# Overlapping the second layer's output projection, residual statistics and normalisation with the tail of the edge aggregation

A Trainium2 kernel in raw Bass, reviewed for correctness before it was run.

## The reference

~~~python
import numpy as np
import jax
import jax.numpy as jnp
def _softmax(x, axis=-1):
    return jax.nn.softmax(x, axis=axis)
def _gelu(x):
    return jax.nn.gelu(x, approximate=True)
def _silu(x):
    return jax.nn.silu(x)
def _sigmoid(x):
    return jax.nn.sigmoid(x)
def _layernorm(x, axis=-1, eps=1e-05):
    m = jnp.mean(x, axis=axis, keepdims=True)
    v = jnp.var(x, axis=axis, keepdims=True)
    return (x - m) / jnp.sqrt(v + eps)
def _scatter_add(tgt, idx, src, axis=0):
    return tgt.at[idx].add(src)
def _segment_sum(src, seg, n):
    return jax.ops.segment_sum(src, seg, n)
kernel_name = 'mk_gnn_resnorm_d2_gnn_r8_118ed0'
def setup_inputs(seed: int=0):
    np.random.seed(seed)
    _w = jnp.asarray
    def _rec_inputs():
        import jax
        import jax.numpy as jnp
        _gk = jax.random.key(seed)
        x = -0.0002117 + 1 * jax.random.normal(jax.random.fold_in(_gk, 1), (6250, 256), jnp.float32)
        _s = jax.random.randint(jax.random.fold_in(_gk, 2), (50000,), 0, 6250, jnp.int32)
        _d = jax.random.randint(jax.random.fold_in(_gk, 3), (50000,), 0, 6250, jnp.int32)
        _loop = jnp.arange(6250, dtype=jnp.int32)
        src = jnp.concatenate([_s, _d, _loop])
        dst = jnp.concatenate([_d, _s, _loop])
        _o = jnp.argsort(dst, stable=True)
        src = src[_o]
        dst = dst[_o]
        edge_weight = jax.random.uniform(jax.random.fold_in(_gk, 13), (106250,), jnp.float32, 0.0, 0.999998)
        edge_weight_n2 = jax.random.uniform(jax.random.fold_in(_gk, 14), (106250,), jnp.float32, 0.0, 0.999998)
        return (x, src, dst, edge_weight, edge_weight_n2)
    x, src, dst, edge_weight, edge_weight_n2 = _rec_inputs()
    def _L0_gnn_setup():
        import jax, jax.numpy as jnp
        import numpy as np
        N_NODES = 12500
        N_EDGES = 100000
        DIM = 256
        EPS = 1e-05
        key = jax.random.key(seed)
        ks = jax.random.split(key, 12)
        H = DIM
        s = 1.0 / np.sqrt(H)
        s2 = 1.0 / np.sqrt(2 * H)
        return {'feat': jax.random.normal(ks[0], (N_NODES, DIM), dtype=jnp.float32), 'src': jax.random.randint(ks[1], (N_EDGES,), 0, N_NODES, dtype=jnp.int32), 'dst': jax.random.randint(ks[2], (N_EDGES,), 0, N_NODES, dtype=jnp.int32), 'iw': jax.random.uniform(ks[3], (N_EDGES,), dtype=jnp.float32), 'ow': jax.random.uniform(ks[4], (N_EDGES,), dtype=jnp.float32), 'gamma': jnp.ones((DIM,), jnp.float32), 'beta': jnp.zeros((DIM,), jnp.float32), 'W_in': jax.random.uniform(ks[5], (H, H), jnp.float32, -s, s), 'b_in': jax.random.uniform(ks[6], (H,), jnp.float32, -s, s), 'W_out': jax.random.uniform(ks[7], (H, H), jnp.float32, -s, s), 'b_out': jax.random.uniform(ks[8], (H,), jnp.float32, -s, s), 'W_x2i': jax.random.uniform(ks[9], (2 * H, 2 * H), jnp.float32, -s2, s2), 'b_x2i': jax.random.uniform(ks[10], (2 * H,), jnp.float32, -s2, s2), 'W_h2h': jax.random.uniform(ks[11], (H, 2 * H), jnp.float32, -s, s)}
    _L0_gnn_all = _L0_gnn_setup()
    _L0_gnn_in = {k: v for k, v in _L0_gnn_all.items() if k in ('gamma', 'beta', 'W_in', 'b_in', 'W_out', 'b_out', 'W_x2i', 'b_x2i', 'W_h2h')}
    del _L0_gnn_all
    def _L1_gnn_setup():
        import jax, jax.numpy as jnp
        import numpy as np
        N = 12500
        E = 400000
        F_IN = 256
        F_OUT = 256
        def _spmm(edge_index, edge_weight, x, n):
            dst, src = (edge_index[0], edge_index[1])
            msg = edge_weight[:, None] * x[src]
            return jax.ops.segment_sum(msg, dst, num_segments=n)
        key = jax.random.key(seed)
        k1, k2, k3, k4, k5 = jax.random.split(key, 5)
        feature = jax.random.normal(k1, (N, F_IN), dtype=jnp.float32)
        edge_index = jax.random.randint(k2, (2, E), 0, N)
        edge_weight = jax.random.uniform(k3, (E,), dtype=jnp.float32)
        stdv = 1.0 / np.sqrt(F_OUT)
        weight = jax.random.uniform(k4, (F_IN, F_OUT), dtype=jnp.float32, minval=-stdv, maxval=stdv)
        bias = jax.random.uniform(k5, (F_OUT,), dtype=jnp.float32, minval=-stdv, maxval=stdv)
        return {'feature': feature, 'edge_weight': edge_weight, 'weight': weight, 'bias': bias, 'edge_index': edge_index, 'mode': 2}
    _L1_gnn_all = _L1_gnn_setup()
    _L1_gnn_in = {k: v for k, v in _L1_gnn_all.items() if k in ('weight', 'bias')}
    del _L1_gnn_all
    return {'x': x, 'src': src, 'dst': dst, 'edge_weight': edge_weight, 'edge_weight_n2': edge_weight_n2, 'L0_gnn_gamma': _L0_gnn_in['gamma'], 'L0_gnn_beta': _L0_gnn_in['beta'], 'L0_gnn_W_in': _L0_gnn_in['W_in'], 'L0_gnn_b_in': _L0_gnn_in['b_in'], 'L0_gnn_W_out': _L0_gnn_in['W_out'], 'L0_gnn_b_out': _L0_gnn_in['b_out'], 'L0_gnn_W_x2i': _L0_gnn_in['W_x2i'], 'L0_gnn_b_x2i': _L0_gnn_in['b_x2i'], 'L0_gnn_W_h2h': _L0_gnn_in['W_h2h'], 'L1_gnn_weight': _L1_gnn_in['weight'], 'L1_gnn_bias': _L1_gnn_in['bias']}
def reference(x, src, dst, edge_weight, edge_weight_n2, L0_gnn_gamma, L0_gnn_beta, L0_gnn_W_in, L0_gnn_b_in, L0_gnn_W_out, L0_gnn_b_out, L0_gnn_W_x2i, L0_gnn_b_x2i, L0_gnn_W_h2h, L1_gnn_weight, L1_gnn_bias):
    import jax
    import jax.numpy as jnp
    def _L0_gnn_ref(feat, src, dst, iw, ow, gamma, beta, W_in, b_in, W_out, b_out, W_x2i, b_x2i, W_h2h):
        import jax, jax.numpy as jnp
        import numpy as np
        N_NODES = 12500
        N_EDGES = 100000
        DIM = 256
        EPS = 1e-05
        N = feat.shape[0]
        num_steps = 1
        mean = jnp.mean(feat, axis=0)
        var = jnp.var(feat, axis=0)
        h = (feat - mean) * jax.lax.rsqrt(var + EPS) * gamma + beta
        for _ in range(num_steps):
            feat_in = h @ W_in + b_in
            feat_out = h @ W_out + b_out
            a_in = jax.ops.segment_sum(feat_in[src] * iw[:, None], dst, num_segments=N)
            a_out = jax.ops.segment_sum(feat_out[dst] * ow[:, None], src, num_segments=N)
            a = jnp.concatenate((a_in, a_out), axis=1)
            xi = a @ W_x2i + b_x2i
            hh = h @ W_h2h
            i_i, i_n = jnp.split(xi, 2, axis=1)
            h_i, h_n = jnp.split(hh, 2, axis=1)
            input_gate = jax.nn.sigmoid(i_i + h_i)
            new_gate = jnp.tanh(i_n + h_n)
            h = new_gate + input_gate * (h - new_gate)
        return h
    def _L1_gnn_ref(feature, edge_weight, weight, bias, edge_index, mode):
        import jax, jax.numpy as jnp
        import numpy as np
        N = 12500
        E = 400000
        F_IN = 256
        F_OUT = 256
        def _spmm(edge_index, edge_weight, x, n):
            dst, src = (edge_index[0], edge_index[1])
            msg = edge_weight[:, None] * x[src]
            return jax.ops.segment_sum(msg, dst, num_segments=n)
        if mode in (1, 2):
            feature = feature - jnp.mean(feature, axis=0, keepdims=True)
        if mode == 2:
            std = jnp.std(feature, axis=0, ddof=1) + 0.0001
            feature = feature / std
        support = _spmm(edge_index, edge_weight, feature, feature.shape[0])
        output = support @ weight
        return output + bias
    edge_index = jnp.stack([src, dst])
    x = _layernorm(x + _L0_gnn_ref(x, src, dst, edge_weight, edge_weight_n2, L0_gnn_gamma, L0_gnn_beta, L0_gnn_W_in, L0_gnn_b_in, L0_gnn_W_out, L0_gnn_b_out, L0_gnn_W_x2i, L0_gnn_b_x2i, L0_gnn_W_h2h), axis=-1)
    x = _layernorm(x + _L1_gnn_ref(x, edge_weight, L1_gnn_weight, L1_gnn_bias, edge_index, 2), axis=-1)
    return x
_drawn_inputs = setup_inputs
def setup_inputs(seed=0):
    import zlib
    import numpy as np
    out = dict(_drawn_inputs(seed))
    spreads = {'L0_gnn_gamma': (1.0, 0.2), 'L0_gnn_beta': (0.0, 0.1)}
    factors = {'L0_gnn_b_x2i': 8.0}
    for name, (base, spread) in spreads.items():
        noise = np.random.default_rng([zlib.crc32(name.encode()), seed]).standard_normal(out[name].shape)
        drawn = base * np.exp(spread * noise) if base else spread * noise
        out[name] = jnp.asarray(drawn.astype(out[name].dtype))
    for name, factor in factors.items():
        out[name] = (out[name] * factor).astype(out[name].dtype)
    return out
~~~

## The kernel before

This version passed the check below.

Parts that the change does not touch are left out, as marked.

~~~python
import concourse.bass as bass
import concourse.mybir as mybir
from contextlib import ExitStack
P = 128
N, D, E = 6250, 256, 106250
NT = -(-N // P)
NTP = NT + 1
FULL = N // P
TAIL = N - FULL * P
CPG = 4
GE = CPG * P
NG = -(-(E // GE + NT) // 8) * 8
NG_PLAIN = -(-(-(-E // GE)) // 8) * 8
NC = NG * CPG
NM = NG_PLAIN * CPG
NX = NC - NM
UR = 256
NU = E // UR + NT
RW = 4
SUMS = 258
MW = 260
MROWS = NU * UR + NG * GE - E
SPAN = 6
SPANS = FULL // SPAN
FIRST = 20
GATES = 3
RING = 4
LAST_ROWS = 11
LAST_HOTS = 6
LAST_SUMS = 3
NCH = -(-(E // P + NT) // (4 * CPG)) * 4 * CPG
DEST_BITS = 10
EPS = 1e-5
F32 = mybir.dt.float32
I32 = mybir.dt.int32
ALU = mybir.AluOpType
ACT = mybir.ActivationFunctionType
AX = mybir.AxisListType
class Chain:
    def __init__(self, engine, semaphore, base=0):
        self.engine, self.semaphore, self.base, self.n = engine, semaphore, base, 0
    def __call__(self, instruction):
        instruction.then_inc(self.semaphore, 1)
        self.n += 1
        self.engine.wait_ge(self.semaphore, self.base + self.n)
def need(engine, semaphore, value):
    if not isinstance(value, int) or value > 0:
        engine.wait_ge(semaphore, value)
def is_tile(t):
    return not isinstance(t, int) or 0 <= t < NT
def over_tiles(engine, step, after=0, lag=1, turn=2):
    peeled = -(-lag // turn)
    for t in range(turn * peeled):
        step(t, t % turn)
    with engine.Fori(peeled, FULL // turn) as i:
        for s in range(turn):
            step(turn * i + s, s)
    for t in range(FULL, FULL + 1 + after):
        step(t, t % turn)
def gnn_program(nc, x, src, dst, edge_weight, edge_weight_n2, gamma, beta, w_in, b_in, w_out, b_out,
                w_x2i, b_x2i, w_h2h, w_l1, b_l1, out):
    ctx = ExitStack()
    with ctx:
        def sb(name, shape, dt=F32):
            return ctx.enter_context(nc.sbuf_tensor(name, shape, dt))
        def dram(name, shape, dt=F32):
            return nc.dram_tensor(name, shape, dt, kind="Internal").ap()
        class Semaphores(dict):
            def __missing__(self, name):
                self[name] = ctx.enter_context(nc.semaphore(name))
                return self[name]
        S = Semaphores()
        const_rows = dram("const_rows", [2, 2 * D])
# ... lines 74 to 78 left out
        gate_rows = dram("gate_rows", [NT * P, 3 * D])
        node_a = sb("node_a", [P, NTP, D])
        node_c = sb("node_c", [P, NTP, MW])
        X_AT = RING * CPG * MW + 2 * NC
        work = sb("work", [P, X_AT + 4160])
        def area(at, shape, dt=F32):
            n = 1
            for d in shape:
                n *= d
            v = work[:, at:at + n]
            if len(shape) == 2:
                v = v.rearrange("p (a b) -> p a b", b=shape[1])
            elif len(shape) == 3:
                v = v.rearrange("p (a b c) -> p a b c", b=shape[1], c=shape[2])
            return v if dt == F32 else v.bitcast(dt)
        flat_c = node_c[:, :, :].rearrange("p t d -> p (t d)")
        def part_c(k, n=1):
            return flat_c[:, k * NC:(k + n) * NC]
        win, mask, scan, rank, half_win, half_unit, upper_half, win_b = (part_c(k) for k in range(8))
        mask_i, scan_i = mask.bitcast(I32), scan.bitcast(I32)
# ... lines 99 to 108 left out
        slot, src_id = slot_f.bitcast(I32), src_f.bitcast(I32)
        raw_si, raw_di = area(0, [NC], I32), area(NC, [NC], I32)
        raw_place = slot_f
        raw = [area(2 * NC, [NC]), half_unit, area(X_AT - 2 * NC, [NC]), area(X_AT - NC, [NC])]
        carried = columns[:, 4 * D + 3 * NC:4 * D + 7 * NC].rearrange("p (c k) -> p c k", k=RW)
        back = columns[:, 0:4 * NU].rearrange("p (c k) -> p c k", k=2)
        wx = sb("wx", [P, 4, 2 * D])
        wh = sb("wh", [P, 2, 2 * D])
        back_id = wh[:, :, :].rearrange("p k n -> p (k n)").bitcast(I32)[:, 0:2 * NU]
        w1 = sb("w1", [P, 2, D])
        gamma_b, beta_b, b1_b = sb("gamma_b", [P, D]), sb("beta_b", [P, D]), sb("b1_b", [P, D])
        bias_b = sb("bias_b", [P, 4 * D])
# ... lines 121 to 124 left out
        ident, ones, upper = sb("ident", [P, P]), sb("ones", [P, P]), sb("upper", [P, P])
        iota = sb("iota", [P, P])
        iota_w = sb("iota_w", [P, NTP])
        iota_u = flat_c[:, 12 * NC:12 * NC + NU]
# ... lines 129 to 137 left out
        endcol_c, spare_col = sb("endcol_c", [P, 1]), sb("spare_col", [P, 1])
        chunk_wins = sb("chunk_wins", [1, NCH // 4], I32)
        two_dests = sb("two_dests", [1, NU // 2], I32)
        dlow, dhigh = sb("dlow", [P, 2]), sb("dhigh", [P, 2])
# ... lines 142 to 151 left out
        stage = sb("stage", [P, RING, CPG], I32)
        bn6, mv, rstd = sb("bn6", [P, 2, 6]), sb("mv", [P, 4, 2]), sb("rstd", [P, 4, 1])
        mv_all, rstd_all = kept[:, 0:2 * NT].rearrange("p (t k) -> p t k", k=2), kept[:, 2 * NT:3 * NT]
        big = area(0, [RING, CPG, MW])
        hot_at = RING * CPG * MW
        hot = area(hot_at, [2, CPG, P])
        hot_b = [area(hot_at + 1024 + k * GE, [CPG, P]) for k in range(2)] + [v.rearrange("p (a b) -> p a b", b=P) for v in (bio_b, bx_b)]
        hot_w = area(hot_at + 1024, [2, CPG, P])
        hot_ahead = area(hot_at + 4928, [GE])
        tab = area(hot_at + 2048, [2, D])
        place_b = area(hot_at + 2560, [2, GE])
        extra = hot_at + 3584
        cx, cg, ct = (area(extra + a, [n]) for a, n in ((0, D), (D, 3 * D), (4 * D, D)))
        pair = area(hot_at + 2048, [RING, 4, MW])
        gates_in = columns[:, 8 * D:8 * D + GATES * 4 * D].rearrange("p (k n) -> p k n", k=GATES)
        ub, gb = area(2048, [2, 2 * D]), area(3072, [2, 2 * D])
        st = area(hot_at, [2, 4, P])
        node_rows = area(hot_at + 2048, [2, D])
        result = area(0, [2 * RING, D])
        xn, hn = area(hot_at + 1024, [2, D]), area(hot_at + 1536, [2, D])
        shifted = area(hot_at + 1024, [2, 2 * D])
        mean_t = area(hot_at + 2048, [2, P])
        last_hot = [hot[:, k, :, :] for k in range(2)] + [area(hot_at + 2304 + k * GE, [CPG, P]) for k in range(LAST_HOTS - 2)]
        last_rows = [big[:, k, :, 0:D] for k in range(RING)] + [area(hot_at + 2304 + (LAST_HOTS - 2) * GE, [CPG, D])] + [
            columns[:, 4 * NU + k * CPG * D:4 * NU + (k + 1) * CPG * D].rearrange("p (j d) -> p j d", d=D)
            for k in range(LAST_ROWS - RING - 1)]
        xs, xt = area(X_AT, [RING, 2 * D]), area(X_AT + 3904, [D])
        shift_t, bio_t, w_t = area(X_AT + 2048, [2, P]), area(X_AT + 2304, [4, P]), area(X_AT + 2880, [8, P])
        const_row = xs[0:1, 2:4, :]
        in_sums = node_a[:, :, :].rearrange("p t d -> p (t d)").rearrange("p (k n) -> p k n", k=2)
        low_tiles = NTP // 2
        in_w_row = flat_c[0:1, low_tiles * MW:low_tiles * MW + NTP * P]
        in_w = sb("in_w", [P, NT])
        neg_mean = in_w
        const_b = area(0, [2, 2 * D])
        def hot_flat(h):
            return hot[:, h, :, :].rearrange("p a b -> p (a b)")
        def halves(v):
            return v.rearrange("p (k n) -> p k n", k=2)
        def bank(name, n=1):
            return ctx.enter_context(nc.psum_tensor(name, [P, n * 2 * D], F32))
# ... lines 193 to 196 left out
        numbers_in, numbers_out, rows_out = banks67[:, NM:NM + P], ps[5][:, 0:P], ps[5][:, P:P + 1]
        def tile_of(table, t, d=D):
            return table[:, bass.ds(t, 1), 0:d].rearrange("p o d -> p (o d)")
        def row_view(v):
            return v.rearrange("(o n) -> o n", o=1)
        edges = ((src, raw_si, "ends_loaded"), (dst, raw_di, "ends_loaded"),
                 (edge_weight, raw[2], "weight_loaded"), (edge_weight_n2, raw[3], "weight_loaded"))
        PLAIN, ALL = NG_PLAIN // RING, NG // RING
        PAIRS = NU // 2
        def pairs_of(g):
            done = [(n * PAIRS + RING * (PLAIN - FIRST) - 1) // (RING * (PLAIN - FIRST)) for n in (g - RING * FIRST, g + 1 - RING * FIRST)]
            return list(range(max(done[0], 0), min(done[1], PAIRS)))
        PACKED = NTP // 2
        LOW_BITS, WIN_BITS = 13, 6
        RANKED = 14
        CLEARED = 2 * NTP // 5
        BASES_T = 5
        LAST = NCH // CPG
        LAST_TURNS = LAST // RING
        LOADS_W = 11 * 16
        STATS = FULL // 2 + 1
        SUMMED = FULL // (2 * RING)
        SQUARED = SUMMED + 1 + FULL // 4
        SHIFTS = SQUARED + 5
        XPAIRS = FULL // 2
        X_SHIFT = 1 + XPAIRS // RING
        PREP = RANKED
        BATCHES = -(-NT // RING)
        def batch(b):
            return range(b * RING, min((b + 1) * RING, NT))
        block = ctx.enter_context(nc.Block())
        @block.sync
        def _(sp):
            sp.wait_ge(S["pads_set"], 1)
            full2 = (E - P * GE) // GE
            even = full2 // 16 * 16
            for a, to, loaded in edges:
                v = to.rearrange("p (h q) -> p h q", h=2)
                rows = a[0:(P + full2) * GE].rearrange("(g q) -> g q", q=GE)
                sp.dma_start(v[:, 0, :], rows[0:P, :]).then_inc(S[loaded], 16)
                sp.dma_start(v[0:even, 1, :], rows[P:P + even, :]).then_inc(S[loaded], 16)
            sp.wait_ge(S["flagged"], 1)
            general = nc.sync.value_load(flag[0:1, 0:1], min_val=0, max_val=1)
            with sp.If(general):
                sp.wait_ge(S["re_empty"], 1)
                for g in range(NG // 16):
                    sp.dma_start(records[g * 16 * GE:(g + 1) * 16 * GE, :].rearrange("(p q) k -> p (q k)", p=P),
# ... lines 244 to 284 left out
            def out_turn(i, first=False):
                for s in range(RING):
                    out_loads(RING * i + s, s)
                    if first and s == 1:
                        sp.wait_ge(S["slots_ready"], 1)
                        sp.dma_start(in_w_row.rearrange("p (k d) -> p k d", d=D),
# ... lines 291 to 338 left out
            def x1_store(k, n=SPAN):
                sp.wait_ge(S["x1_made"], k * SPAN + n)
                sp.dma_start(x1_table[bass.ds(k * (SPAN * P), n * P), :].rearrange("(t p) d -> p t d", p=P),
                             node_c[:, bass.ds(k * SPAN, n), 0:D]).then_inc(S["x1_stored"], 16)
            for t in range(3 * SPAN):
                gates_load(t, t % GATES)
# ... lines 345 to 355 left out
            for b in range(BATCHES):
                t, r = b * RING, b % 2 * RING
                sp.wait_ge(S["result"], b + 1)
                if b < BATCHES - 1:
                    sp.dma_start(out[t * P:(t + RING) * P, :].rearrange("(t p) d -> p t d", p=P),
                                 result[:, r:r + RING, :]).then_inc(S[f"result_stored{b % 2}"], 16)
                else:
                    for lo, hi in ((0, TAIL // 16 * 16), (TAIL // 16 * 16, TAIL)):
                        sp.dma_start(out[t * P + lo:t * P + hi, :], result[lo:hi, r, :]).then_inc(S[f"result_stored{b % 2}"], 16)
            sp.wait_ge(S["result_stored0"], 16 * (BATCHES // 2 + 2))
            sp.wait_ge(S["result_stored1"], 16 * (BATCHES // 2))
            sp.wait_ge(S["zero_rows"], 16 * NTP)
        @block.gpsimd
        def _(pool):
# ... lines 370 to 425 left out
            def x_and_new(t, s):
# ... lines 427 to 437 left out
                pool.sem_inc(S["may"], 1)
                nc.gpsimd.tensor_tensor(y, y, xn[:, s % 2, :], ALU.add).then_inc(S["e_y"], 1)
            over_tiles(pool, x_and_new, turn=SPAN)
            pool.wait_ge(S["x1_ready"], 1)
# ... lines 442 to 444 left out
            for g in range(LAST):
                k = g % LAST_ROWS
                if g >= LAST_ROWS:
                    pool.wait_ge(S["second_mm"], g - LAST_ROWS + 1)
                    pool.sem_inc(S["may"], 1)
                for j in range(CPG):
# ... lines 451 to 454 left out
        def _(act):
# ... lines 456 to 594 left out
            def gates_step(t, s):
                r = 1 - s
                if is_tile(t):
                    need(act, S["e_turned"], t - 1)
                    act.sem_inc(S["may"], 1)
                    nc.scalar.activation(node_rows[:, s, :], tile_of(node_c, t), ACT.Copy).then_inc(S["e_rows"], 1)
                if is_tile(t - 1):
                    need(act, S["e_mm"], t - 2)
# ... lines 603 to 639 left out
            def last_deviation(b):
                act.wait_ge(S["e_mv"], NT + batch(b)[-1] + 1)
                act.sem_inc(S["may"], 1)
                ts = slice(batch(b)[0], batch(b)[-1] + 1)
                nc.scalar.activation(rstd_all[:, ts], mv_all[:, ts, 1], ACT.Sqrt, bias=eps_c[:, :]).then_inc(S["l_dev"], 1)
            def last_normalise(b):
                act.wait_ge(S["l_rstd"], b + 1)
                need(act, S[f"result_stored{b % 2}"], b // 2 * 16)
                act.sem_inc(S["may"], 1)
                for t in batch(b):
                    last = nc.scalar.activation(result[:, t % (2 * RING), :], node_c[:, t, 0:D], ACT.Identity,
                                                bias=neg_mean[:, t:t + 1], scale=rstd_all[:, t:t + 1])
                last.then_inc(S["result"], 1)
            for b in range(BATCHES):
                last_deviation(b)
                last_normalise(b)
        @block.tensor
        def _(pe):
# ... lines 658 to 695 left out
            def in_mm(i, s):
# ... lines 697 to 704 left out
                last.then_inc(S["in_mm"], 1)
            def in_turn(i, after=None):
                for s in range(RING):
                    in_mm(i, s)
                    if after:
                        after(i, s)
            def x_sum(i, s):
                pe.wait_ge(S[f"xs_loaded{s}"], 16 * i)
                nc.tensor.matmul(ps[0][:, :], ones[:, :], xs[:, s, :], start=isinstance(i, int) and s == 0, stop=False).then_inc(S["x_used"], 1)
            def x_square_sum(i, s):
                pe.wait_ge(S["x_sq"], RING * (i - X_SHIFT) + s - 1)
# ... lines 716 to 856 left out
            def gates_step(t, s):
# ... lines 858 to 863 left out
                if is_tile(t - 1):
                    r, b = 1 - s % 2, 2 + (s - 1) % 3
                    pe.wait_ge(S["e_out"], t)
                    need(pe, S["gate_sums"], t - 3)
                    for k in range(4):
                        last = nc.tensor.matmul(ps[b][:, :], st[:, r, k, :], wx[:, k, :], start=k == 0, stop=k == 3)
                    last.then_inc(S["e_mm"], 1)
            over_tiles(pe, gates_step, 1, turn=SPAN)
            def x1_sums(i, s):
                pe.wait_ge(S["x1_made"], NT)
                t = 2 * (RING * i + s)
                nc.tensor.matmul(ps[6][:, :], ones[:, :], node_c[:, t:t + 2, 0:D], start=t == 0, stop=False)
            def last_x1_sum():
                nc.tensor.matmul(ps[6][:, 0:D], ones[0:TAIL, :], node_c[0:TAIL, FULL, 0:D], start=False, stop=True).then_inc(S["x1_sum"], 1)
            def pair_sum(k, s, first=False):
                pe.wait_ge(S["x1_sq"], k + 1)
                nc.tensor.matmul(ps[7][:, :], ones[:, :], shifted[:, s, :], start=first, stop=False).then_inc(S["x1_sq_used"], 1)
            def last_pair_sum(k, s):
                pe.wait_ge(S["x1_sq"], k + 1)
                nc.tensor.matmul(ps[7][:, 0:D], ones[0:TAIL, :], shifted[0:TAIL, s, 0:D], start=False, stop=True).then_inc(S["x1_sq_used"], 1)
            def second_turn(i, after=None):
                for s in range(RING):
                    g = RING * i + s
                    k, h = g % LAST_ROWS, g % LAST_HOTS
                    pe.wait_ge(S[f"second_rows{k}"], (g // LAST_ROWS + 1) * 16 * CPG)
                    pe.wait_ge(S["second_hot"], g + 1)
                    need(pe, S["second_added"], g - LAST_SUMS + 1)
                    for j in range(CPG):
                        for d in range(2):
                            last = nc.tensor.matmul(ps[2 * (g % LAST_SUMS) + j // 2][:, (2 * (j % 2) + d) * P:(2 * (j % 2) + d + 1) * P],
                                                    last_rows[k][:, j, d * P:(d + 1) * P], last_hot[h][:, j, :], start=True, stop=True)
                    last.then_inc(S["second_mm"], 1)
                    if after:
                        after(i, s)
            for i in range(SUMMED):
                second_turn(i, x1_sums)
            last_x1_sum()
            second_turn(SUMMED)
            def pairs(i, s):
                if s % 2:
                    pair_sum(2 * (i - SUMMED - 1) + s // 2, s // 2, first=isinstance(i, int) and i == SUMMED + 1 and s == 1)
            second_turn(SUMMED + 1, pairs)
            for i in range(SUMMED + 2, SQUARED):
                second_turn(i, pairs)
            second_turn(SQUARED)
            last_pair_sum(STATS - 1, 0)
            second_turn(SQUARED + 1)
            second_turn(SQUARED + 2)
            pe.wait_ge(S["d_var"], 3)
            for k in range(2):
                nc.tensor.transpose(ps[6][:, k * P:(k + 1) * P], mean_b[:, k * P:(k + 1) * P], ident[:, :])
                last = nc.tensor.transpose(ps[7][:, k * P:(k + 1) * P], scale_b[:, k * P:(k + 1) * P], ident[:, :])
            last.then_inc(S["d_turned"], 1)
            second_turn(SQUARED + 3)
            pe.wait_ge(S["w1_scaled"], 1)
            for k in range(2):
                last = nc.tensor.matmul(ps[7][:, 0:D], mean_t[:, k, :], w1[:, k, :], start=k == 0, stop=k == 1)
            last.then_inc(S["shift_mm"], 1)
            for i in range(SQUARED + 4, LAST_TURNS):
                second_turn(i)
            pe.wait_ge(S["second_done"], 1)
            for t in range(NT):
                if t >= 8:
                    pe.wait_ge(S["e_y"], NT + t - 7)
                for k in range(2):
                    last = nc.tensor.matmul(ps[t % 8][:, 0:D], node_a[:, t, k * P:(k + 1) * P], w1[:, k, :], start=k == 0, stop=k == 1)
                last.then_inc(S["e_mm"], 1)
        @block.vector
        def _(dve):
            link = Chain(dve, S["dve_chain"])
            V = nc.vector
            V.memset(raw_si[:, GE:2 * GE], NT * P)
            V.memset(raw_di[:, GE:2 * GE], N - 1)
            V.memset(raw[2][:, GE:2 * GE], 0.0)
            V.memset(raw[3][:, GE:2 * GE], 0.0)
            link(V.memset(xs[0:1, 0, 0:1], 0.0))
            dve.sem_inc(S["pads_set"], 1)
            V.memset(rest_cnt[:, :], 0.0)
            link(V.memset(rest_code, 0.0))
            V.memset(node_a[:, 0:CLEARED, :], 0.0).then_inc(S["sums_cleared"], 1)
            dve.wait_ge(S["ends_loaded"], 16 * 8)
            link(V.tensor_copy(raw[1], raw_di))
            def mean_of(to, sums, n=N):
                link(V.tensor_scalar(to[:, :], sums[:, 0:D], 1.0 / n, None, ALU.mult))
                link(V.scalar_tensor_tensor(to[:, :], sums[:, D:2 * D], 1.0 / n, to[:, :], ALU.mult, ALU.add))
            def by_half(v):
                return v.rearrange("p (h q) -> p h q", h=2)
            def low_high():
                V.tensor_reduce(dlow[:, :], by_half(raw[1]), AX.X, ALU.min)
                link(V.tensor_reduce(dhigh[:, :], by_half(raw[1]), AX.X, ALU.max))
            low_high()
# ... lines 955 to 958 left out
            dve.wait_ge(S["widest"], 2)
            link(V.tensor_scalar(flag[0:1, 0:1], ps[6][0:1, 0:1], 1.0, None, ALU.min))
            dve.sem_inc(S["flagged"], 1)
            general = V.value_load(flag[0:1, 0:1], min_val=0, max_val=1)
            with dve.If(general):
# ... lines 964 to 981 left out
                sub(V.tensor_copy(win_b, scan_i))
                sub(V.tensor_scalar(win_b, win_b, float(NT), None, ALU.is_equal))
                sub(V.tensor_tensor(win, win, win_b, ALU.add))
                sub(V.memset(rank, 0.0))
                with dve.Fori(0, NTP) as w:
                    chain = Chain(dve, S["re_count"], w * 4)
                    chain(V.tensor_scalar(mask, win, iota_w[:, bass.ds(w, 1)], None, ALU.is_equal))
                    chain(V.tensor_tensor_scan(scan, mask, mask, 0.0, ALU.add, ALU.max))
                    V.tensor_copy(cnt[:, bass.ds(w, 1)], scan[:, NC - 1:NC])
# ... lines 991 to 1134 left out
            def hot_in(g, s, numbers):
                need(dve, S["in_mm"], g - 1)
                V.tensor_tensor(hot[:, s % 2, :, :], numbers[:, :].rearrange("p (o n) -> p o n", o=1).broadcast_to([P, CPG, P]),
                                place[:, bass.ds(g * CPG, CPG)].rearrange("p (c o) -> p c o", o=1).broadcast_to([P, CPG, P]),
                                ALU.is_equal).then_inc(S["in_hot"], 1)
            def two_lows(i, s):
                v = V.value_load(low_two[0:1, bass.ds(2 * i + s // 2, 1)], min_val=0, max_val=((N - P) << LOW_BITS) + N - P)
# ... lines 1142 to 1214 left out
            RANKS_X = 3 * (X_SHIFT - 1)
# ... lines 1216 to 1326 left out
            def out_hots(i, s, numbers=numbers_out, hots=None):
# ... lines 1328 to 1330 left out
                if numbers is numbers_out:
                    V.tensor_tensor(hot_flat(h)[:, 0:GE], place_b[:, h, :], rows_out.broadcast_to([P, GE]), ALU.is_equal).then_inc(S["out_hot"], 1)
                else:
                    V.tensor_scalar(hot_flat(h) if hots is None else hots, place_b[:, h, :], pcol[:, :], None, ALU.is_equal).then_inc(S["out_hot"], 1)
                need(dve, S[f"sent{s}"], i * 16 * CPG)
                dve.sem_inc(S["may"], 1)
# ... lines 1337 to 1339 left out
                V.tensor_tensor(hot_w[:, h, :, :], numbers.rearrange("p (o n) -> p o n", o=1).broadcast_to([P, CPG, P]),
                                place[:, bass.ds(g * CPG, CPG)].rearrange("p (c o) -> p c o", o=1).broadcast_to([P, CPG, P]),
                                ALU.is_equal).then_inc(S["w_hot"], 1)
            def out_turn(i, tiles, first=False):
                for s in range(RING):
# ... lines 1345 to 1373 left out
            for i in range(n):
                V.memset(node_c[:, i * low_tiles // n:(i + 1) * low_tiles // n, :], 0.0).then_inc(S["sums_zeroed"], 1)
                out_turn(NT + i, False)
            add_weights(PLAIN - 1, 2)
# ... lines 1378 to 1409 left out
            def hot_back(q, k, n):
                dve.wait_ge(S[f"back_load{k}"], 16 * n)
                need(dve, S["back_mm"], 2 * (q - RING + 1))
                V.tensor_tensor(hot_b[k], iota_ps[:, :].rearrange("p (o n) -> p o n", o=1).broadcast_to([P, CPG, P]),
                                pair[:, k, :, D + 2:D + 3].broadcast_to([P, CPG, P]), ALU.is_equal).then_inc(S["back_hot"], 1)
            def windows(n, of, table=four_wins):
                v = V.value_load(table[0:1, bass.ds(n, 1)], min_val=0, max_val=1 << (4 * WIN_BITS))
                return [((v >> (WIN_BITS * u)) & ((1 << WIN_BITS) - 1)).with_bounds(min_val=0, max_val=NT) for u in of]
# ... lines 1418 to 1449 left out
            V.tensor_copy(in_w[:, :], ps[6][:, 0:NT])
            V.memset(node_c[:, low_tiles:NTP, :], 0.0).then_inc(S["sums_zeroed"], 1)
            dve.wait_ge(S["sums_zeroed"], n + 1)
            for g in range(RING * FIRST, NG_PLAIN):
# ... lines 1454 to 1468 left out
            def stats(y, t, s):
                dve.wait_ge(S["e_y"], t + 1)
                need(dve, S["e_mv"], t - 1)
                dve.sem_inc(S["may"], 1)
                V.bn_stats(bn6[:, s, :], y).then_inc(S["e_bn"], 1)
            def mean_var(t, s):
                dve.wait_ge(S["e_bn"], t + 1)
                need(dve, S["mv_kept"], t - 1)
                dve.sem_inc(S["may"], 1)
                V.bn_aggr(mv[:, s, :], bn6[:, s, :]).then_inc(S["e_mv"], 1)
            def gates_step(t, s):
                r = 1 - s
                if is_tile(t - 1):
                    chain = Chain(dve, S["u_chain"], 2 * (t - 1))
                    dve.wait_ge(S["e_mm"], t)
                    need(dve, S["gates_made"], t - 2)
                    dve.sem_inc(S["may"], 1)
# ... lines 1486 to 1493 left out
                if is_tile(t - 5):
                    dve.wait_ge(S["e_mv"], t - 4)
                    V.tensor_scalar(mv_all[:, bass.ds(t - 5, 1), :].rearrange("p a d -> p (a d)"), mv[:, r, :], 0.0, None,
                                    ALU.add).then_inc(S["mv_kept"], 1)
# ... lines 1498 to 1507 left out
            def inverse(k, n=SPAN):
                dve.wait_ge(S["y_dev"], k + 1)
                dve.sem_inc(S["may"], 1)
                r = rstd_all[:, bass.ds(k * SPAN, n)]
                V.reciprocal(r, r).then_inc(S["y_rstd"], 1)
            def kept(n):
                dve.wait_ge(S["mv_kept"], n)
# ... lines 1515 to 1560 left out
            def shift_pair(k, s):
                need(dve, S["x1_sq_used"], k - 1)
                mean = mean_b[:, :].rearrange("p (o d) -> p o d", o=1).broadcast_to([P, 2, D])
                V.tensor_tensor(shifted[:, s, :].rearrange("p (t d) -> p t d", t=2), node_c[:, bass.ds(2 * k, 2), 0:D], mean,
                                ALU.subtract).then_inc(S["x1_shifted"], 1)
            def shift_last(k, s):
                dve.wait_ge(S["x1_sq_used"], k - 1)
                V.tensor_tensor(shifted[0:TAIL, s, 0:D], node_c[0:TAIL, FULL, 0:D], mean_b[0:TAIL, :],
                                ALU.subtract).then_inc(S["x1_shifted"], 1)
            def variance():
# ... lines 1571 to 1573 left out
            def inverse_deviation():
                dve.wait_ge(S["d_var"], 2)
                link(V.tensor_scalar(scale_b[:, :], scale_b[:, :], 1e-4, None, ALU.add))
                link(V.reciprocal(scale_b[:, :], scale_b[:, :]))
                dve.sem_inc(S["d_var"], 1)
            def scale_weights():
                dve.wait_ge(S["d_turned"], 1)
                V.tensor_scalar(mean_t, halves(ps[6][:, 0:D]), -1.0, None, ALU.mult)
                link(V.tensor_copy(dev[:, :], ps[7][:, 0:D].rearrange("p (k n) -> p k n", k=2)[:, :, 0]))
                for k in range(2):
                    last = V.tensor_scalar(w1[:, k, :], w1[:, k, :], dev[:, k:k + 1], None, ALU.mult)
                link(last)
                dve.sem_inc(S["w1_scaled"], 1)
            def keep_shift():
                dve.wait_ge(S["shift_mm"], 1)
                link(V.tensor_copy(mean_b[:, :], ps[7][:, 0:D]))
            def add_shift(t, n):
                bias = b1_b[:, :].rearrange("p (o d) -> p o d", o=1).broadcast_to([P, n, D])
                o = node_c[:, bass.ds(t, n), 0:D]
                V.tensor_tensor(o, o, bias, ALU.add).then_inc(S["x1_biased"], 1)
                dve.wait_ge(S["x1_biased"], 3 * (t // 2 if isinstance(t, int) else now[0] - SHIFTS) + 1)
                for u in range(n):
                    o = tile_of(node_c, t + u)
                    V.scalar_tensor_tensor(o, mean_b[:, :], node_c[:, bass.ds(t + u, 1), D + 1], o, ALU.mult, ALU.add).then_inc(S["x1_biased"], 1)
            def hot_second(g):
                need(dve, S["second_mm"], g - LAST_HOTS + 1)
                for j in range(CPG):
                    last = V.tensor_scalar(last_hot[g % LAST_HOTS][:, j, :], iota[:, :], back[:, g * CPG + j:g * CPG + j + 1, 1],
                                           back[:, g * CPG + j:g * CPG + j + 1, 0], ALU.is_equal, ALU.mult)
                last.then_inc(S["second_hot"], 1)
            def add_second(g, wins):
                dve.wait_ge(S["second_mm"], g + 1)
                for k, w in enumerate(wins):
                    need(dve, S["second_adds"], g * CPG + k)
                    last = V.tensor_tensor(tile_of(node_a, w), tile_of(node_a, w),
                                           ps[2 * (g % LAST_SUMS) + k // 2][:, (k % 2) * D:(k % 2 + 1) * D], ALU.add)
                    last.then_inc(S["second_adds"], 1)
                dve.wait_ge(S["second_adds"], (g + 1) * CPG)
                dve.sem_inc(S["second_added"], 1)
            def second_turn(i):
                for g in range(RING * i, RING * (i + 1)):
                    if g + LAST_HOTS - 1 < LAST:
                        hot_second(g + LAST_HOTS - 1)
                    add_second(g, windows(g, range(CPG), chunk_wins))
            dve.wait_ge(S["back_kept"], 2 * PAIRS)
            for g in range(LAST_HOTS - 1):
                hot_second(g)
            dve.wait_ge(S["in_cleared"], NT)
            link(V.memset(in_sums[:, :, NT * P:NTP * P], 0.0))
            second_turn(0)
            for i in range(1, SUMMED + 1):
                second_turn(i)
            x1_mean()
            for k in range(2):
                shift_pair(k, k)
            second_turn(SUMMED + 1)
            for i in range(SUMMED + 2, SQUARED):
                for s in range(2):
                    shift_pair(2 * (i - SUMMED - 1) + s, s)
                second_turn(i)
            shift_last(STATS - 1, 0)
            second_turn(SQUARED)
            variance()
            second_turn(SQUARED + 1)
            inverse_deviation()
            second_turn(SQUARED + 2)
            scale_weights()
            second_turn(SQUARED + 3)
            keep_shift()
            second_turn(SQUARED + 4)
            for i in range(SHIFTS, SHIFTS + FULL // 2):
                now[0] = i
                add_shift(2 * (i - SHIFTS), 2)
                second_turn(i)
            add_shift(FULL, 1)
            for i in range(SHIFTS + FULL // 2, LAST_TURNS - 1):
                second_turn(i)
            second_turn(LAST_TURNS - 1)
            dve.wait_ge(S["x1_biased"], 3 * (FULL // 2) + 2)
            dve.sem_inc(S["second_done"], 1)
            def last_scale(b):
                ts = slice(batch(b)[0], batch(b)[-1] + 1)
                dve.wait_ge(S["l_dev"], b + 1)
                dve.sem_inc(S["may"], 1)
                link(V.reciprocal(rstd_all[:, ts], rstd_all[:, ts]))
                V.scalar_tensor_tensor(neg_mean[:, ts], mv_all[:, ts, 0], -1.0, rstd_all[:, ts], ALU.mult, ALU.mult).then_inc(S["l_rstd"], 1)
            for t in range(NT + 5):
                if t < NT:
                    dve.wait_ge(S["e_mm"], NT + t + 1)
                    V.tensor_tensor(node_c[:, t, 0:D], node_c[:, t, 0:D], ps[t % 8][:, 0:D], ALU.add).then_inc(S["e_y"], 1)
                if 0 <= t - 1 < NT:
                    dve.wait_ge(S["e_y"], NT + t)
                    dve.wait_ge(S["e_mv"], NT + t - 2)
                    V.bn_stats(bn6[:, (t - 1) % 2, :], node_c[:, t - 1, 0:D]).then_inc(S["e_bn"], 1)
                if 0 <= t - 2 < NT:
                    dve.wait_ge(S["e_bn"], NT + t - 1)
                    dve.sem_inc(S["may"], 1)
                    V.bn_aggr(mv_all[:, t - 2, :], bn6[:, (t - 2) % 2, :]).then_inc(S["e_mv"], 1)
                if t >= 7 and t % RING == 3 and t < NT + 3:
                    last_scale(t // RING - 1)
                if t == NT + 4:
                    last_scale(BATCHES - 1)
_INS = ["x", "src", "dst", "edge_weight", "edge_weight_n2", "L0_gnn_gamma", "L0_gnn_beta", "L0_gnn_W_in",
        "L0_gnn_b_in", "L0_gnn_W_out", "L0_gnn_b_out", "L0_gnn_W_x2i", "L0_gnn_b_x2i", "L0_gnn_W_h2h",
        "L1_gnn_weight", "L1_gnn_bias"]
def kernel(**inputs):
    import numpy as _np
    import concourse.bacc as _bacc
    from concourse import mybir as _mybir
    from concourse.bass_utils import run_bass_kernel_spmd as _run
    nc = _bacc.Bacc("TRN2", target_bir_lowering=False, num_devices=1)
    arrays, args = {}, []
    for name in _INS:
        a = _np.ascontiguousarray(inputs[name])
        arrays[f"in_{name}"] = a
        args.append(nc.dram_tensor(f"in_{name}", a.shape, _mybir.dt.from_np(a.dtype), kind="ExternalInput").ap())
    args.append(nc.dram_tensor("out_0", (N, D), _mybir.dt.float32, kind="ExternalOutput").ap())
    gnn_program(nc, *args)
    r = _run(nc, [arrays], core_ids=[0])
    return r.results[0]["out_0"]
~~~

## The change

The old code waited until all 220 groups of edge chunks had been added into `node_a` before running the 49 output matmuls, the residual adds, the layer-norm statistics and the stores. The new code uses the bound that tile `t` cannot have an edge chunk past index `E // P + t`, so its final matmul can run a fixed lag after group `whole_by(t)`. TensorE issues final matmuls inside its last turns into banks 6 and 7. VectorE interleaves the adds, `bn_stats`, `bn_aggr` and hot-matrix builds between its chunk adds, and the normalised output goes into the dead `wx` buffer so that it no longer shares space with the gather ring.

~~~diff
--- before.py
+++ after.py
@@ -29,8 +29,9 @@
 LAST_HOTS = 6
 LAST_SUMS = 3
 NCH = -(-(E // P + NT) // (4 * CPG)) * 4 * CPG
 DEST_BITS = 10
+FIRST_END = E // P
 EPS = 1e-5
 F32 = mybir.dt.float32
 I32 = mybir.dt.int32
 ALU = mybir.AluOpType
@@ -166,9 +167,9 @@
         gates_in = columns[:, 8 * D:8 * D + GATES * 4 * D].rearrange("p (k n) -> p k n", k=GATES)
         ub, gb = area(2048, [2, 2 * D]), area(3072, [2, 2 * D])
         st = area(hot_at, [2, 4, P])
         node_rows = area(hot_at + 2048, [2, D])
-        result = area(0, [2 * RING, D])
+        result = wx[:, :, :].rearrange("p k (u d) -> p (k u) d", d=D)
         xn, hn = area(hot_at + 1024, [2, D]), area(hot_at + 1536, [2, D])
         shifted = area(hot_at + 1024, [2, 2 * D])
         mean_t = area(hot_at + 2048, [2, P])
         last_hot = [hot[:, k, :, :] for k in range(2)] + [area(hot_at + 2304 + k * GE, [CPG, P]) for k in range(LAST_HOTS - 2)]
@@ -221,8 +222,14 @@
         XPAIRS = FULL // 2
         X_SHIFT = 1 + XPAIRS // RING
         PREP = RANKED
         BATCHES = -(-NT // RING)
+        def final_sum(t):
+            return ps[6 + t // 2 % 2][:, t % 2 * D:(t % 2 + 1) * D]
+        def whole_by(t):
+            return (FIRST_END + t) // CPG
+        def finals_of(g, lag):
+            return [t for t in range(NT) if min(whole_by(t) + lag, LAST) == g]
         def batch(b):
             return range(b * RING, min((b + 1) * RING, NT))
         block = ctx.enter_context(nc.Block())
         @block.sync
@@ -880,12 +887,14 @@
                 nc.tensor.matmul(ps[7][:, :], ones[:, :], shifted[:, s, :], start=first, stop=False).then_inc(S["x1_sq_used"], 1)
             def last_pair_sum(k, s):
                 pe.wait_ge(S["x1_sq"], k + 1)
                 nc.tensor.matmul(ps[7][:, 0:D], ones[0:TAIL, :], shifted[0:TAIL, s, 0:D], start=False, stop=True).then_inc(S["x1_sq_used"], 1)
-            def second_turn(i, after=None):
+            def second_turn(i, after=None, before=None):
                 for s in range(RING):
                     g = RING * i + s
                     k, h = g % LAST_ROWS, g % LAST_HOTS
+                    if before:
+                        before(i, s)
                     pe.wait_ge(S[f"second_rows{k}"], (g // LAST_ROWS + 1) * 16 * CPG)
                     pe.wait_ge(S["second_hot"], g + 1)
                     need(pe, S["second_added"], g - LAST_SUMS + 1)
                     for j in range(CPG):
@@ -918,17 +927,22 @@
             pe.wait_ge(S["w1_scaled"], 1)
             for k in range(2):
                 last = nc.tensor.matmul(ps[7][:, 0:D], mean_t[:, k, :], w1[:, k, :], start=k == 0, stop=k == 1)
             last.then_inc(S["shift_mm"], 1)
+            def final(t):
+                pe.wait_ge(S["second_added"], whole_by(t) + 1)
+                if t >= 4 and t % 2 == 0:
+                    pe.wait_ge(S["e_y"], NT + t - 2)
+                for k in range(2):
+                    last = nc.tensor.matmul(final_sum(t), node_a[:, t, k * P:(k + 1) * P], w1[:, k, :], start=k == 0, stop=k == 1)
+                last.then_inc(S["e_mm"], 1)
+            def finals(i, s):
+                for t in finals_of(RING * i + s, 2):
+                    final(t)
             for i in range(SQUARED + 4, LAST_TURNS):
-                second_turn(i)
-            pe.wait_ge(S["second_done"], 1)
-            for t in range(NT):
-                if t >= 8:
-                    pe.wait_ge(S["e_y"], NT + t - 7)
-                for k in range(2):
-                    last = nc.tensor.matmul(ps[t % 8][:, 0:D], node_a[:, t, k * P:(k + 1) * P], w1[:, k, :], start=k == 0, stop=k == 1)
-                last.then_inc(S["e_mm"], 1)
+                second_turn(i, before=finals)
+            for t in finals_of(LAST, 2):
+                final(t)
         @block.vector
         def _(dve):
             link = Chain(dve, S["dve_chain"])
             V = nc.vector
@@ -1594,31 +1608,61 @@
                 dve.wait_ge(S["x1_biased"], 3 * (t // 2 if isinstance(t, int) else now[0] - SHIFTS) + 1)
                 for u in range(n):
                     o = tile_of(node_c, t + u)
                     V.scalar_tensor_tensor(o, mean_b[:, :], node_c[:, bass.ds(t + u, 1), D + 1], o, ALU.mult, ALU.add).then_inc(S["x1_biased"], 1)
-            def hot_second(g):
-                need(dve, S["second_mm"], g - LAST_HOTS + 1)
-                for j in range(CPG):
-                    last = V.tensor_scalar(last_hot[g % LAST_HOTS][:, j, :], iota[:, :], back[:, g * CPG + j:g * CPG + j + 1, 1],
-                                           back[:, g * CPG + j:g * CPG + j + 1, 0], ALU.is_equal, ALU.mult)
-                last.then_inc(S["second_hot"], 1)
-            def add_second(g, wins):
-                dve.wait_ge(S["second_mm"], g + 1)
-                for k, w in enumerate(wins):
-                    need(dve, S["second_adds"], g * CPG + k)
-                    last = V.tensor_tensor(tile_of(node_a, w), tile_of(node_a, w),
-                                           ps[2 * (g % LAST_SUMS) + k // 2][:, (k % 2) * D:(k % 2 + 1) * D], ALU.add)
-                    last.then_inc(S["second_adds"], 1)
-                dve.wait_ge(S["second_adds"], (g + 1) * CPG)
-                dve.sem_inc(S["second_added"], 1)
+            def last_scale(b):
+                ts = slice(batch(b)[0], batch(b)[-1] + 1)
+                dve.wait_ge(S["l_dev"], b + 1)
+                dve.sem_inc(S["may"], 1)
+                link(V.reciprocal(rstd_all[:, ts], rstd_all[:, ts]))
+                V.scalar_tensor_tensor(neg_mean[:, ts], mv_all[:, ts, 0], -1.0, rstd_all[:, ts], ALU.mult, ALU.mult).then_inc(S["l_rstd"], 1)
+            def final_add(t):
+                dve.wait_ge(S["e_mm"], NT + min(t // 2 * 2 + 2, NT))
+                V.tensor_tensor(node_c[:, t, 0:D], node_c[:, t, 0:D], final_sum(t), ALU.add).then_inc(S["e_y"], 1)
+            def final_stats(t):
+                dve.wait_ge(S["e_y"], NT + t + 1)
+                dve.wait_ge(S["e_mv"], NT + t - 1)
+                V.bn_stats(bn6[:, t % 2, :], node_c[:, t, 0:D]).then_inc(S["e_bn"], 1)
+            def final_mean_var(t):
+                dve.wait_ge(S["e_bn"], NT + t + 1)
+                dve.sem_inc(S["may"], 1)
+                V.bn_aggr(mv_all[:, t, :], bn6[:, t % 2, :]).then_inc(S["e_mv"], 1)
+            def scales_of(g):
+                return [b for b in range(BATCHES) if batch(b)[-1] in finals_of(g - 1, 3)]
+            def hot_second(g, j):
+                if j == 0:
+                    need(dve, S["second_mm"], g - LAST_HOTS + 1)
+                hot_j = V.tensor_scalar(last_hot[g % LAST_HOTS][:, j, :], iota[:, :], back[:, g * CPG + j:g * CPG + j + 1, 1],
+                                        back[:, g * CPG + j:g * CPG + j + 1, 0], ALU.is_equal, ALU.mult)
+                if j == CPG - 1:
+                    hot_j.then_inc(S["second_hot"], 1)
+            def add_second(g, j, w):
+                need(dve, S["second_adds"], g * CPG + j)
+                V.tensor_tensor(tile_of(node_a, w), tile_of(node_a, w),
+                                ps[2 * (g % LAST_SUMS) + j // 2][:, (j % 2) * D:(j % 2 + 1) * D], ALU.add).then_inc(S["second_adds"], 1)
             def second_turn(i):
                 for g in range(RING * i, RING * (i + 1)):
-                    if g + LAST_HOTS - 1 < LAST:
-                        hot_second(g + LAST_HOTS - 1)
-                    add_second(g, windows(g, range(CPG), chunk_wins))
+                    ts = finals_of(g, 3)
+                    for t in ts:
+                        final_add(t)
+                    wins = windows(g, range(CPG), chunk_wins)
+                    dve.wait_ge(S["second_mm"], g + 1)
+                    for j in range(CPG):
+                        add_second(g, j, wins[j])
+                        if j < len(ts):
+                            final_stats(ts[j])
+                        if g + LAST_HOTS - 1 < LAST:
+                            hot_second(g + LAST_HOTS - 1, j)
+                        if j < len(ts):
+                            final_mean_var(ts[j])
+                    dve.wait_ge(S["second_adds"], (g + 1) * CPG)
+                    dve.sem_inc(S["second_added"], 1)
+                    for b in scales_of(g):
+                        last_scale(b)
             dve.wait_ge(S["back_kept"], 2 * PAIRS)
             for g in range(LAST_HOTS - 1):
-                hot_second(g)
+                for j in range(CPG):
+                    hot_second(g, j)
             dve.wait_ge(S["in_cleared"], NT)
             link(V.memset(in_sums[:, :, NT * P:NTP * P], 0.0))
             second_turn(0)
             for i in range(1, SUMMED + 1):
@@ -1645,35 +1689,27 @@
                 now[0] = i
                 add_shift(2 * (i - SHIFTS), 2)
                 second_turn(i)
             add_shift(FULL, 1)
-            for i in range(SHIFTS + FULL // 2, LAST_TURNS - 1):
+            dve.wait_ge(S["x1_biased"], 3 * (FULL // 2) + 2)
+            for i in range(SHIFTS + FULL // 2, LAST_TURNS):
                 second_turn(i)
-            second_turn(LAST_TURNS - 1)
-            dve.wait_ge(S["x1_biased"], 3 * (FULL // 2) + 2)
-            dve.sem_inc(S["second_done"], 1)
-            def last_scale(b):
-                ts = slice(batch(b)[0], batch(b)[-1] + 1)
-                dve.wait_ge(S["l_dev"], b + 1)
-                dve.sem_inc(S["may"], 1)
-                link(V.reciprocal(rstd_all[:, ts], rstd_all[:, ts]))
-                V.scalar_tensor_tensor(neg_mean[:, ts], mv_all[:, ts, 0], -1.0, rstd_all[:, ts], ALU.mult, ALU.mult).then_inc(S["l_rstd"], 1)
-            for t in range(NT + 5):
-                if t < NT:
-                    dve.wait_ge(S["e_mm"], NT + t + 1)
-                    V.tensor_tensor(node_c[:, t, 0:D], node_c[:, t, 0:D], ps[t % 8][:, 0:D], ALU.add).then_inc(S["e_y"], 1)
-                if 0 <= t - 1 < NT:
-                    dve.wait_ge(S["e_y"], NT + t)
-                    dve.wait_ge(S["e_mv"], NT + t - 2)
-                    V.bn_stats(bn6[:, (t - 1) % 2, :], node_c[:, t - 1, 0:D]).then_inc(S["e_bn"], 1)
-                if 0 <= t - 2 < NT:
-                    dve.wait_ge(S["e_bn"], NT + t - 1)
-                    dve.sem_inc(S["may"], 1)
-                    V.bn_aggr(mv_all[:, t - 2, :], bn6[:, (t - 2) % 2, :]).then_inc(S["e_mv"], 1)
-                if t >= 7 and t % RING == 3 and t < NT + 3:
-                    last_scale(t // RING - 1)
-                if t == NT + 4:
-                    last_scale(BATCHES - 1)
+            at_end = finals_of(LAST, 3)
+            for n, t in enumerate(at_end):
+                final_add(t)
+                if n:
+                    final_stats(t - 1)
+                if n > 1:
+                    final_mean_var(t - 2)
+                if n == 1:
+                    for b in scales_of(LAST):
+                        last_scale(b)
+            final_stats(NT - 1)
+            final_mean_var(NT - 2)
+            final_mean_var(NT - 1)
+            for b in range(BATCHES):
+                if batch(b)[-1] in at_end:
+                    last_scale(b)
 _INS = ["x", "src", "dst", "edge_weight", "edge_weight_n2", "L0_gnn_gamma", "L0_gnn_beta", "L0_gnn_W_in",
         "L0_gnn_b_in", "L0_gnn_W_out", "L0_gnn_b_out", "L0_gnn_W_x2i", "L0_gnn_b_x2i", "L0_gnn_W_h2h",
         "L1_gnn_weight", "L1_gnn_bias"]
 def kernel(**inputs):
~~~

## The check

The check is the build for the chip, then a run in the instruction-level simulator with its race detector on. The run must end, and the outputs must be finite and agree with the reference within bounds. The ways it can end:

A. it passes
B. a data race: two accesses to the same memory (SBUF, PSUM or DRAM) that nothing orders, a PSUM bank conflict among them
C. a semaphore race: a wait that different increments can meet, or an increment or clear that is not ordered with a wait and can change what the wait sees
D. deadlock or hang: instructions wait on each other for ever, whether the build finds the cycle, the simulator stops, or the run times out
E. NaN or inf turns up in an output or on the way
F. wrong values: finite, but they differ from the reference by more than the check allows
G. a read of memory that was never written or still holds another tile's data, or an access out of bounds
H. the build refuses the kernel: no space, an operand or instruction that the hardware rules do not allow, or a check of the builder such as low-precision accumulation
I. the chip stops the program with an error

## The review, before the run

Numbers: NT=49, NCH=880, LAST=220 groups, LAST_TURNS=55, SQUARED=19, SHIFTS=24, FIRST_END=830.

**Is tile t complete when it is read?** Each tile takes at most `c//128 + 1` chunks. Tile `t` therefore ends at or before chunk 830+t for any edge distribution. `whole_by(t)` is 207 for t=0,1, 208 for t=2..5, and so on to 219 for t=46..48. PE waits `second_added >= whole_by(t) + 1`, and VectorE increments that only after waiting for the group's four `second_adds`. Padding chunks should target the spare tile 49. Even a zero add to tile 0 there would be ordered, because VectorE waits on `e_mm` at group 210.

**Coverage.** With lag 2, PE does {0,1} at g=209, four tiles per group through {38..41} at g=219, then {42..48} after the loop. With lag 3, VectorE does {0,1} at 210, four per group through {34..37} at 219, then {38..48} in `at_end`. No group has more than four tiles, so the `j < len(ts)` slots suffice. `scales_of` gives batch 0 at g=212, batch 7 at g=219 and batch 8 inside `at_end`; batches 9 to 12 follow. All 13 are scaled once and in order.

**Banks 6 and 7.** Chunk sums use banks 0 to 5. A pair of tiles shares a bank, and `final_add` waits for the whole pair: `NT + min(t // 2 * 2 + 2, NT)`. The lone t=48 waits for NT+49, which is reached. PE reuses a bank after `e_y >= NT + t - 2`, which means adds 0..t-3 are done, exactly the pair four tiles back. First use is ordered after `keep_shift` and `scale_weights` by `second_added`. The odd tile's `start` clears written-bits, but the even tile's group has already stopped.

**Deadlock.** At g=211, PE's t=6 and t=8 need adds 2..5. VectorE makes these at the head of group 211, before its wait `second_mm >= 212`. Their matmuls were issued at g=210, and VectorE reaches group 211 on `second_mm >= 211`. The pattern repeats through 219. In the tail, t=42 needs adds 38 and 39, whose matmuls precede group 219; t=44, 46 and 48 follow the same step. `last_scale(b)` waits on ScalarE, which may wait for the store of batch b-3; nothing there depends back on later VectorE work.

**Statistics.** `final_stats(t)` waits for its own add and for `e_mv >= NT + t - 1`, meaning aggregate t-2 is done, which fits two `bn6` slots. The tail runs stats(47), aggregate(46), stats(48), aggregate(47), aggregate(48). ScalarE's `e_mv` threshold for each batch still matches.

**Shift before final add.** `x1_biased` reaches 24*3+2=74 and is awaited before turn 48. Finals start at group 210, in turn 52.

**Hot ring.** Group g+5 reuses the slot of g-1, guarded by `second_mm >= g`. The increment sits on j=3 of an in-order engine. Chunk adds keep their one-by-one `second_adds` waits.

**`result` in `wx`.** [4,512] viewed as [8,256] is contiguous and fits 2*RING tiles. The last reader shown is the gates matmul, long ordered before ScalarE's first write. Leaving `area(0, ...)` is required, because `last_rows` is still live there.

**Shapes and numerics.** Operands and order within each tile's sum are unchanged, and the tail row counts and store waits are untouched.

Least trust goes to omitted lines. If `kept`, which holds `mv_all` and `rstd_all`, aliased a live gather buffer, the earlier statistics would collide. A hidden wait on the removed `second_done` would hang. Neither is suggested by the shown code: the only `second_done` wait was PE's, and it is removed too. Dynamic writes `tile_of(node_a, w)` beside static PE reads touch different tiles at run time.

Chances: A 0.87, B 0.05, C 0.01, D 0.03, E 0.005, F 0.02, G 0.005, H 0.01, I 0.00.

Forecast: A

## The result

The version passed the check. It also gave the right result on a Trainium2 chip.

## Which parts matter

Each of these was run through the same check:

- the change without its part at lines 922 to 930 (from `for i in range(SQUARED + 4, LAST_TURNS):`) of the kernel before: deadlocked ("DeadlockException: Deadlock detected! / simulate(): machine quiescent with 39 timeline(s) still parked — deadlock: /   core 0 I-17819: parked on SemWait { wait: SyncWait { sync_type: semaphore, id: 204, ant_name: Some("e_mv"), wait_mode: sem_ge_imm, wait_value: Some(53), wait_reg: None }, receive_overhead_ns: 4 }")
- the change without its part at lines 1598 to 1675 (from `def hot_second(g):`) of the kernel before: deadlocked ("DeadlockException: Deadlock detected! / simulate(): machine quiescent with 21 timeline(s) still parked — deadlock: /   core 0 I-17819: parked on SemWait { wait: SyncWait { sync_type: semaphore, id: 204, ant_name: Some("e_mv"), wait_mode: sem_ge_imm, wait_value: Some(53), wait_reg: None }, receive_overhead_ns: 4 }")

## Why

The version passed the check and was right on a chip. The two runs with a part left out decide one point: TensorE's early final matmuls and VectorE's interleaved finals need each other. The rest below comes from counting lines, and the slips named are not run.

**Without the TensorE part.** VectorE, at the head of group 210, runs `final_add(0)` and waits for `e_mm` at NT+2 = 51. The first layer left `e_mm` at 49. In the old TensorE code the next increment comes after every remaining `second_turn` and after `pe.wait_ge(S["second_done"], 1)`.

TensorE cannot get there. Group 213 needs `second_added` at 211, and VectorE has closed only groups 0 to 209, so it stands at 210. Nothing in the shown code increments `second_done` any more either, which alone would park TensorE.

**Without the VectorE part.** TensorE runs `final(2)` to `final(5)` before group 210's own matmuls, and `final(4)` waits for `e_y` at 51. Old VectorE makes those adds only after all 220 groups. It waits first for `second_mm` at 211, which TensorE would raise after `final(4)`.

Both messages print the same parked wait, `e_mv` at 53. This fits ScalarE's `last_deviation(0)`, NT+3+1. It is a waiter downstream of the cycle.

**Lags.** With lag 2 on TensorE and lag 3 on VectorE, adds 0 and 1 sit at the head of group 210, ahead of `dve.wait_ge(S["second_mm"], g + 1)`. That releases `final(4)`. With a VectorE lag of 4 those adds would fall in group 211, and the second cycle above would return.

**Banks 6 and 7.** Two tiles share a bank. `dve.wait_ge(S["e_mm"], NT + min(t // 2 * 2 + 2, NT))` holds VectorE until both are written. `pe.wait_ge(S["e_y"], NT + t - 2)` holds TensorE until the pair four tiles back has been added. Waiting for NT+t+1 alone would let VectorE read an even tile while TensorE writes its neighbour. The Trainium skill's PSUM page counts that as a collision even at disjoint columns. The `min` serves tile 48, which has no partner.

**Completeness of a tile.** If chunks are laid out tile after tile in ascending order, rounding up adds at most one chunk per tile. Tile t then ends no later than chunk 830+t. TensorE waits for `whole_by(t) + 1` closed groups, and a group closes only after its four `second_adds`.

The endpoints come from `randint`, so a tile holds roughly 2,200 edges, and early tiles finish far before group 207. The passing run therefore says little about how tight the bound is; the arithmetic carries it. The lines that lay out the chunks are left out.

**Statistics and scaling.** `final_stats(t)` waits for its own add and for aggregate t-2, which fits two `bn6` slots. `scales_of` waits one more group, and `last_scale(b)` waits for `l_dev`, which ScalarE raises after the batch's aggregates. All 13 batches are scaled once: 0 to 7 inside groups 212 to 219, 8 to 12 at the end.

**`result` in `wx`.** Eight 256-wide rows fit exactly, and the last `wx` reader shown is the first layer's `gates_step`. The evidence does not show that the move was needed. The old area covers only ring slots 0 and 1. Their last users are groups 209 and 210, and the first `result` write follows group 212's `last_scale(0)`. Keeping `area(0, ...)` was not run.

## On a chip

A chip run is shown here and it gave the right result. The check's race detector counts a PSUM bank conflict as a data race. On a chip, the Trainium skill's PSUM page says, TensorE and VectorE meeting in one bank and quadrant raises an error and spoils data; against that, banks 6 and 7 have the pair waits in the code.

## The review in hindsight

The forecast was right. The deciding step was the deadlock paragraph. It found that VectorE makes the adds that group 211 needs "at the head of group 211, before its wait `second_mm >= 212`", and that their matmuls were issued at g=210. The two deadlocked runs show how much hangs on that interlock: each breaks it from one side. The pair wait on banks 6 and 7 and the per-tile chunk bound were also worked out with numbers.

One statement does not hold by the lines shown: "Leaving `area(0, ...)` is required, because `last_rows` is still live there." It was assumed without counting slots. With `k = g % LAST_ROWS` and 11 slots, group 209 takes slot 0 and group 210 slot 1, and no later group below 220 returns to either. The 2048 words of the old `result` lie within those two slots of 1040 words each. ScalarE's first write comes after `l_rstd` reaches 1 at the end of group 212, so those slots are already dead. The error made a safe move look necessary and did not affect the forecast.

The bound on tile completion was accepted for "any edge distribution". That rests on the ascending chunk layout, whose lines are left out. The aside that a zero add to tile 0 would be ordered through `e_mm` at group 210 misses group 208: nothing shown orders that group's adds against `final(0)`, which waits for groups 0 to 207.

## What to carry to other kernels

When work is moved from after a loop into its last trips on two engines, write down for the first few trips which wait stands before which increment on each engine. Both runs with one side left in its old order deadlocked. Where two results share a PSUM bank and quadrant, make the reader wait for both writes and the writer for both reads, since the Trainium skill's PSUM page treats two engines at disjoint columns of one bank and quadrant as colliding. The first parked wait a deadlock message prints may be downstream: here both runs print the same `e_mv` wait for two different cycles.
